# A change to a kernel

A Trainium2 kernel in raw Bass. Each change is traced through the code before it is run; then its result is given, and at the end why.

## The inputs

From the reference program:

~~~python
kernel_name = 'mk_hybrid_d1_jaxref_r8_621e21'
~~~

The reference program's inputs, by name, type and shape:

~~~text
L0_attn_a_q: float32 [4, 1024, 128]
L0_attn_a_w_qs: float32 [128, 1024]
L0_attn_a_w_ks: float32 [128, 1024]
L0_attn_a_w_vs: float32 [128, 1024]
L0_attn_a_w_rel_pos_k: float32 [192, 1024]
L0_attn_a_rel_embed_bias: float32 [1, 8, 1, 128]
L0_attn_a_rel_pos_bias: float32 [1, 8, 1, 128]
L0_attn_a_w_out: float32 [1024, 128]
L0_attn_a_b_out: float32 [128]
L0_attn_b_Wq: float32 [128, 128]
L0_attn_b_bq: float32 [128]
L0_attn_b_Wk: float32 [128, 8]
L0_attn_b_bk: float32 [8]
L0_attn_b_Wv: float32 [128, 8]
L0_attn_b_bv: float32 [8]
L0_attn_b_Wo: float32 [128, 128]
L0_attn_b_bo: float32 [128]
L0_ffn_Wg: float32 [8, 128]
L0_ffn_W1: float32 [8, 512, 128]
L0_ffn_b1: float32 [8, 512]
L0_ffn_Wo: float32 [128, 256]
L0_ffn_bo: float32 [128]
~~~

## The kernel

This version passes the check below. Parts that the changes do not touch are left out, as marked.

~~~python
import collections
import math
from contextlib import ExitStack
import numpy as np
import concourse.bass as bass
from concourse import mybir
from concourse.alu_op_type import AluOpType as ALU
F32 = mybir.dt.float32
F32R = mybir.dt.float32r
U32 = mybir.dt.uint32
I32 = mybir.dt.int32
ACT = mybir.ActivationFunctionType
AX = mybir.AxisListType.X
B, L, D = 4, 1024, 128
NT = B * L // 128
H, DK = 8, 128
NF = 96
E, FH = 8, 256
HB, DB = 16, 8
EPS_LN = 1e-5
EPS_TOPK = 1e-9
RW = 1152
NSP = 9
NP = 7
LATENCY = {"PE": 200, "ACT": 120, "DVE": 150, "POOL": 120, "DMA": 0}
SLACK = 4000.0
NEG = -1e30
NTI = H * NT
NQ = NTI // 4
NFT, NFL = 75, 64
NDUP = 128 - NFT
NFB = NFT + NFL - NDUP
NHC = B * H
LN_ORDER = [(0, 0), (0, 1), (1, 0), (0, 2), (1, 1), (0, 3), (1, 2), (1, 3), (2, 0), (2, 1), (3, 0), (2, 2), (3, 1), (2, 3),
            (3, 2), (3, 3)]
PARTS = ((0, 1), (2,), (3,)), ((0, 1), (2,))
PT = [[2 * L // 128 * len(p) + E - 1 for p in parts] for parts in PARTS]
PG = [[(t + 3) // 4 for t in row] for row in PT]
PP = [[(t + 1) // 2 for t in row] for row in PT]
MT = PT[0][0] + 1
ROWS = list(range(NT)), [n for k in range(8) for n in (3 * k, 3 * k + 1, 3 * k + 2, 24 + k)]
SC = float(DK) ** -0.5
SIGNALS = (
    "const b_masked w1_sub m_const "
    "d_rw d_rr d_w d_tab    d_late  d_bias d_wo  d_zero d_wb    d_out "
    "ln_t g_mm prod_mm u_mm ga_mm r_mm s_mm t_mm pv_mm out_mm xt_mm "
    "m_rmm m_tr m_mm m_ftr m_pmm m_dmm b_pmm b_vmm b_mmm b_nmt b_smm b_pvmm b_ot0 b_ot1 b_at b_omm "
    "ln_sd g_exp wg_hi ws_hi wc_hi tab_hi u_hi ga_hi xn_hi nat_hi "
    "r_act p_exp p_hi o_hi m_xhi m_sig m_wsum m_thi m_dsig w1_hi  b_whi  b_y b_yh b_keys b_exp b_os b_ahi "
    "dve_step ln_var ln_xn xn_lo nat_lo wg_lo w_mixed ws_lo wc_lo tab_lo x_bias "
    "u_lo ga_lo o_lo r_dve s_add p_lo r_inv x_add x_fin g_lg g_sub g_done "
    "m_hot m_rk m_map m_xd m_slot m_xlo m_gate m_dgate m_dsum m_sum m_tlo m_out w1_lo  b_wlo  b_init b_y2 b_vals b_max "
    "b_nm b_q2 b_ao0 b_ao1 b_alo b_out "
).split()
def splits(p):
    return lambda b, bank: [("ln_stats", p, b), ("ln_total", p, b), ("ln_scale", p, b, 0), ("ln_turn", p, b, 0, bank),
                            ("ln_scale", p, b, 1), ("ln_turn", p, b, 1, bank)]
def gates(g, b):
    return [(u, g, b) for u in ("gt_logits", "gt_best", "gt_place", "gt_share", "gt_combine")]
def ln_rank(p, b):
    return LN_ORDER.index((p, b))
def at(counts, f, part):
    return sum(counts[0]) * f + sum(counts[f][:part])
def part_of(f, n):
    return [n // 8 in p for p in PARTS[f]].index(True)
def rank(f, n):
    return NT * f + ROWS[f].index(n)
def place(f, b):
    part = part_of(f, 8 * b)
    return [("m_rank", f, b)] + ([("m_slot", f, part)] if b == PARTS[f][part][-1] else [])
def disp(f, part):
    return [("m_disp", f, n) for b in PARTS[f][part] for n in range(8 * b, 8 * b + 8)]
def plan_a():
    ln = splits(0)(0, 6)
    p = [("mix", 0), ("load", 1)] + ln[:3] + [("table", 0), ln[3], ("prod", 0, 7), ln[4], ("table", 1), ln[5]]
    p += [("u", 0, 0, 2), ("u", 0, 1, 3), ("copy", 0), ("g", 0, 4)]
    for t in range(3):
        p += [("r", t, 0), ("r", t, 1), ("r", t, 2), ("rout", t)]
        if t:
            p.append(("rin", t - 1))
# ... lines 81 to 148 left out
def last_norm(f):
    ln, gate = splits(2 * f + 1)(B - 1, 7), gates(f, B - 1)
    return [ln[:2], ln[2:3], ln[3:5], ln[5:], gate[:2], gate[2:4], gate[4:]]
def slot_pairs(f, first):
    groups = [(part, g) for part in range(len(PARTS[f])) for g in range(PG[f][part])]
    r, p = [], [("m_turn", f, 0, 0, 6), ("m_load", f, 0, 2)]
    for k, (part, g) in enumerate(groups):
        if k + 1 < len(groups):
            p.append(("m_turn", f, *groups[k + 1], 6))
            if k + 3 < len(groups):
                p.append(("m_load", f, *groups[k + 3]))
        for n in range(2 * g, min(2 * g + 2, PP[f][part])):
            j = len(r)
            r.append(p + [("m_mm", f, part, n, 2 * (j % 3 if j < first else j % 2)), ("m_store", f, part, n)])
            p = []
    return r
def back(f, k, fin, proj):
    r = [("m_sum", f, ROWS[f][k])] if k < NT and (f == 0 or ROWS[f][k] < 24) else []
    return r + [(u, f, ROWS[f][i], bank) for u, i, bank in (("m_fin", k - 1, fin), ("m_proj", k - 2, proj)) if 0 <= i < NT]
# ... lines 168 to 174 left out
    first, every = last[0] + 5, 1.1
    p, nb, early = [], 0, list(more[:6])
    for j, units in enumerate(slot_pairs(f, first)):
# ... lines 178 to 181 left out
        if nb > 10 and early:
            p.append(early.pop(0))
    p += [("m_gath", f, n) for n in range(8 * B - 8, 8 * B)]
    rest = [u for n in range(nb, NT + 2) for u in back(f, n, 3 + n % 2, 5)]
    rest.insert(len(rest) // 2, ("m_bias", f, B - 1))
    return p + spread(early + more[6:], rest + [("b_zero", 1)])
def plan_last():
    f, side = 1, dict(enumerate(last_norm(1) + [[("m_weigh",)]]))
    side.setdefault(10, []).append(("m_bias", 1, B - 1))
    side.setdefault(14, []).append(("m_bias", 1, 2))
    for part in range(2):
        side.setdefault(sum(PP[f][:part + 1]) - 1, []).extend(("m_gath", f, n) for b in PARTS[f][part] for n in range(8 * b, 8 * b + 8))
    first, p, k = PP[f][0] + 3, [], 0
    pairs = slot_pairs(f, first)
    def step(k, turn):
        r = [("m_dense", 24 + k // 4, k % 4, 2 * (turn % 2))] if k < NT else []
        return r + back(f, k, 7 - 3 * (k % 2), 5)
    turn = first
    for j, units in enumerate(pairs):
        if j >= first:
            units = [(*u[:4], 2 * (turn % 2)) if u[0] == "m_mm" else u for u in units]
            turn += 1
        p += units + side.pop(j, [])
        if j >= first:
            p += step(k, turn)
            k, turn = k + 1, turn + 1
    while k < NT + 2:
        p += step(k, turn)
        k, turn = k + 1, turn + 1
    return p
def spread(many, few, start=0):
    r, at = list(many[:start]), 0
    rest = many[start:]
    for i, m in enumerate(rest):
        r.append(m)
        upto = len(few) * (i + 1) // len(rest)
        r += few[at:upto]
        at = upto
    return r
def plan_b():
    def first(b):
        keys = [[("b_keys", b, half, q) for q in range(4)] for half in range(2)]
        return [("b_in", b, 4, 0), ("b_in", b, 4, 1), ("b_in2", b, 4, 0), ("b_in2", b, 4, 1)] + keys[0] + [
            ("b_in", b, 0, 0), ("b_in", b, 0, 1), ("b_in2", b, 0, 0), ("b_in2", b, 0, 1)] + keys[1] + [("b_vals", b)]
    def maxima(n):
        b, g = n // 4, n % 4
        return [("b_max", b, g, I, q, part) for I in range(7, -1, -1) for q in range(4) for part in range(1 + I // 4)]
    def heads(n):
        b, g = n // 4, n % 4
        return [(u, b, g, half) for u in ("b_in", "b_in2") for half in range(2)] if g else first(b) if b else []
    def shifts(n):
        return [("b_shift", n // 4, n % 4)] + [("b_shift2", n // 4, n % 4, half) for half in range(2)]
    def scores(n):
        b, g = n // 4, n % 4
        r, prev = [], []
        for ch in range(2):
            for J in range(4 * ch + 3, -1, -1):
                r += [("b_s", b, g, ch, J, q) for q in range(3)] + prev + [("b_s", b, g, ch, J, 3)]
                prev = [("b_pv", b, g, ch, J)] + ([("b_norm", b, g, ch)] if J == 0 else [])
        return r, prev
    def beside(b):
        r = (splits(3)(b - 1, 7) + gates(1, b - 1) + place(1, b - 1) if b else [])
        return r + (splits(2)(b + 1, 7) + [("xb_bias", b + 1)] if b + 1 < B else [("m_bias", 1, c) for c in PARTS[1][0]])
    lines, due = {}, {}
    def line(name, units, start, end):
        for i, u in enumerate(units):
            lines.setdefault(name, []).append(u)
            due[u] = start + (end - start) * (i + 0.5) / len(units)
# ... lines 250 to 345 left out
    def idle(u):
        f, here, lost = dict(free), {}, 0.0
        for i, (e, ns, need, make) in enumerate(steps(u)):
            ready = max([here.get(k, at_.get(k, 0.0)) for k in need] + [0.0])
            start = f["POOL"] if e == "DMA" else max(f[e], ready)
            if e == "PE" or i == 0 and e == "DVE":
                lost += start - f[e]
            f[e] = start + ns
            for k in make:
                here[k] = f[e] + LATENCY[e]
        return lost, f, here
# ... lines 357 to 381 left out
        _, f, here = idle(u)
# ... lines 383 to 391 left out
def mm3(e, out, lh, ll, rh, rl):
    e.matmul(out, lh, rh, start=True, stop=False)
    e.matmul(out, lh, rl, start=False, stop=False)
    return e.matmul(out, ll, rh, start=False, stop=True)
def over(ap, *pairs):
    return bass.AP(ap.tensor, ap.offset, [ap.ap[0], *[list(q) for q in pairs]])
class Program:
    def __init__(self, nc, dram):
        self.nc, self.dr = nc, dram
        self.ctx = ExitStack()
        with self.ctx as ctx:
            self.S = {n: ctx.enter_context(nc.semaphore(n)) for n in SIGNALS}
            self.d_x = [ctx.enter_context(nc.semaphore(f"d_x{b}")) for b in range(2)]
            self.d_rout = [ctx.enter_context(nc.semaphore(f"d_rout{i}")) for i in range(4)]
            self.d_rin = [ctx.enter_context(nc.semaphore(f"d_rin{i}")) for i in range(NSP)]
            self.d_copy = [ctx.enter_context(nc.semaphore(f"d_copy{i}")) for i in range(2)]
            self.d_spill = [ctx.enter_context(nc.semaphore(f"d_spill{i}")) for i in range(3)]
            self.d_fetch = [ctx.enter_context(nc.semaphore(f"d_fetch{i}")) for i in range(3)]
            self.d_w1 = [ctx.enter_context(nc.semaphore(f"d_w1_{k}")) for k in range(2)]
            self.memory()
            self.d_scat = [ctx.enter_context(nc.semaphore(f"d_scat{i}")) for i in range(2)]
            self.d_xs = [ctx.enter_context(nc.semaphore(f"d_xs{i}")) for i in range(2)]
            self.d_scat_last = ctx.enter_context(nc.semaphore("d_scat_last"))
            self.d_gs = [ctx.enter_context(nc.semaphore(f"d_gs{i}")) for i in range(4)]
            self.d_gath = [ctx.enter_context(nc.semaphore(f"d_gath{i}")) for i in range(NP)]
# ... lines 417 to 424 left out
    def memory(self):
        nc = self.nc
        keep = lambda n, s, d=F32: self.ctx.enter_context(nc.sbuf_tensor(n, s, d))
        self.ps = self.ctx.enter_context(nc.psum_tensor("ps", [128, 8, 512], F32))
# ... lines 429 to 444 left out
        with ExitStack() as c:
            st = lambda n, s, d=F32: c.enter_context(nc.sbuf_tensor("a_" + n, s, d))
# ... lines 447 to 449 left out
        with ExitStack() as c:
            self.w1st, self.w1r = (c.enter_context(nc.sbuf_tensor("a_" + n, [128, 2, 512], F32)) for n in ("w1st", "w1r"))
        self.share = []
        for skip in (3712, 2048):
            with ExitStack() as c:
                c.enter_context(nc.sbuf_tensor(f"a_skip{skip}", [128, skip], F32))
                self.share.append(c.enter_context(nc.sbuf_tensor(f"a_share{skip}", [128, 512], F32)))
        sb = lambda n, s, d=F32: self.ctx.enter_context(nc.sbuf_tensor("m_" + n, s, d))
# ... lines 458 to 462 left out
        self.tmp, self.rk = sb("tmp", [128, 320]), sb("rk", [128, B, 72])
# ... lines 464 to 468 left out
        self.xsd = [nc.dram_tensor(f"xsd{i}", (PT[0][i] * 128, 128), F32, kind="Internal").ap() for i in range(3)]
        self.gsd = [nc.dram_tensor(f"gsd{i}", (PT[0][i] * 128, FH), F32, kind="Internal").ap() for i in range(3)]
        with ExitStack() as c:
            sb = lambda n, s, d=F32: c.enter_context(nc.sbuf_tensor("a_" + n, s, d))
# ... lines 473 to 488 left out
            self.wsp = nc.dram_tensor("wsp", (H, 128, 1024), F32, kind="Internal").ap()
            self.rdr = nc.dram_tensor("rdr", (2, 512), F32, kind="Internal").ap()
            self.scr = nc.dram_tensor("scr", (4, 128, RW), F32, kind="Internal").ap()
# ... lines 492 to 494 left out
        sb = lambda n, s, d=F32: self.ctx.enter_context(nc.sbuf_tensor("r_" + n, s, d))
# ... lines 496 to 512 left out
        self.gg, self.sig, self.acc, self.th, self.tl = [], [], [], [], []
        self.gb = self.P[:, :, :].rearrange("p s (k n) -> p s k n", k=2)
        for f in range(2):
            with ExitStack() as c:
                buf = lambda n, s, d=F32: c.enter_context(nc.sbuf_tensor(f"m_{n}{f}", s, d))
                self.gg.append(buf("gg", [128, 4, 2, FH]))
                self.sig.append(buf("sig", [128, 3, 2, FH]))
                self.acc.append(buf("acc", [128, 2, FH]))
                self.th.append(buf("th", [128, 2, FH], F32R))
                self.tl.append(buf("tl", [128, 2, FH], F32R))
                if f == 0:
                    self.xn8 = buf("xn", [128, 8, 128])
                else:
                    self.dsig, self.dacc = buf("dsig", [128, 2, 2, FH]), buf("dacc", [128, 2, FH])
            self.K.append(sb(f"K{1 - f}", [128, 4, L], F32R))
            self.Q.append(sb(f"Q{1 - f}", [128, 4, L], F32R))
        self.K.reverse()
        self.Q.reverse()
    def bottom_row(self, e, out, name, sem, cs):
        v = self.dr[name][:, cs]
        e.dma_start(out[0:127, :], bass.AP(v.tensor, v.offset, [[0, 127], [1, cs.stop - cs.start]])).then_inc(sem, 16)
        e.dma_start(out[127:128, :], v[1:2, :]).then_inc(sem, 16)
    def sync(self, e):
        S, dr = self.S, self.dr
        xin = dr["q"].rearrange("(n p) d -> p n d", p=128)
        def weight_loads(h):
            hs = slice(128 * h, 128 * h + 128)
            for k, name in enumerate(("wq_t", "wk_t", "wv_t")):
                e.dma_start(self.wst[:, k, :], dr[name][hs, :]).then_inc(S["d_w"], 16)
            e.dma_start(self.gst[:, :, :], dr["wrel_t"][hs, :].rearrange("j (a f) -> j a f", a=2)).then_inc(S["d_w"], 16)
            e.dma_start(self.wx[:, 512:640], dr["w_out"][hs, :]).then_inc(S["d_w"], 16)
# ... lines 544 to 605 left out
        for plan in self.plans[1:]:
            for u in plan:
                if u[0] == "m_load":
                    self.load_rows(e, u)
                elif u[0] == "m_store":
# ... lines 611 to 613 left out
                    if f and part == 0 and n == 0:
                        e.wait_ge(S["m_sum"], NT)
                    rows = self.gsd[part][256 * n:256 * n + 128 * k, :].rearrange("(k p) d -> p k d", p=128)
                    e.dma_start(rows, self.gg[f][:, i % 4, 0:k, :]).then_inc(self.d_gs[i % 4], 16)
        xo = dr["out"].rearrange("(n p) d -> p n d", p=128)
        for b in range(B):
            e.wait_ge(S["m_out"], max(rank(1, n) for n in range(8 * b, 8 * b + 8)) + 1)
            e.dma_start(xo[:, 8 * b:8 * b + 8, :], self.x[:, 8 * b:8 * b + 8, :]).then_inc(S["d_out"], 16)
        e.wait_ge(S["d_out"], 16 * B)
    def load_rows(self, e, u):
        S = self.S
        _, f, part, g = u
# ... lines 626 to 636 left out
    def first_attention_done(self, e):
        S = self.S
        e.wait_ge(S["x_fin"], 2 * B)
        e.wait_ge(S["g_done"], B - 1)
        e.wait_ge(S["out_mm"], NQ)
        e.wait_ge(S["g_mm"], B - 1)
        e.wait_ge(S["g_exp"], B - 1)
        for t in range(NTI - 4, NTI):
            e.wait_ge(self.d_rout[t % 4], 16 * (t // 4 + 1))
    def gpsimd(self, e):
        S = self.S
# ... lines 648 to 686 left out
        for u in self.plans[1]:
# ... lines 688 to 706 left out
            elif u[0] == "b_zero":
                if u[1]:
                    e.wait_ge(S["m_ftr"], NT)
                    e.wait_ge(S["m_pmm"], NT)
                e.memset(self.K[u[1]][:, :, :].bitcast(F32), 0.0).then_inc(S["const"], 1)
            else:
# ... lines 713 to 715 left out
    def gpsimd_routed(self, e, u):
        S = self.S
        if u[0] == "m_disp":
# ... lines 719 to 732 left out
            for k in range(2):
                e.indirect_dma_start(self.xsd[part], bass.IndirectOffsetOnAxis(self.slot[:, k, n:n + 1], 0), rows,
                                     None).then_inc(sem, 16)
        elif u[0] == "m_gath":
            _, f, n = u
            i, part = NT * f + n, part_of(f, n)
            if n == 8 * PARTS[f][part][0]:
                end = at(PP, f, part + 1)
                for p in range(end - 4, end):
                    e.wait_ge(self.d_gs[p % 4], 16 * (p // 4 + 1))
            if i == 0:
                e.wait_ge(S["b_wlo"], 1)
            if i >= NP:
                e.wait_ge(S["m_sum"], rank(*divmod(i - NP, NT)) + 1 if n >= NP or f == 0 else NT)
            for k in range(2):
                e.indirect_dma_start(self.gb[:, i % NP, k, :], None, self.gsd[part],
                                     bass.IndirectOffsetOnAxis(self.slot[:, k, n:n + 1], 0)).then_inc(self.d_gath[i % NP], 16)
    def tensor(self, e):
        self.bank_free = {}
        self.expert = [e.alloc_register(f"expert{i}") for i in range(16)]
        self.tensor_attention_a(e)
        self.tensor_attention_b(e)
        for u in self.plans[2]:
            self.tensor_side(e, u)
    def tensor_side(self, e, u):
        S, ps, free = self.S, self.ps, self.bank_free
# ... lines 759 to 785 left out
    def rows_of(self, p, b, half):
        return self.xn8[:, 4 * half:4 * half + 4, :] if p == 1 and b == B - 1 else self.xn[:, :, :]
    def tensor_routed(self, e, u):
        S, ps, free = self.S, self.ps, self.bank_free
        if u[0] == "m_rank":
            _, f, b = u
            r = B * f + b + 1
            if r == 1:
                e.wait_ge(S["m_const"], 4)
            e.wait_ge(S["m_hot"], r)
            e.wait_ge(*free[7])
            e.matmul(ps[:, 7, 0:72], self.upper[:, :], self.both[:, :, :].rearrange("p n e -> p (n e)"), start=True, stop=False)
# ... lines 798 to 821 left out
                e.wait_ge(S["m_xlo"], at(PG, f, part) + n // 2 + 1)
            for t in range(2 * n, min(2 * n + 2, PT[f][part])):
                hb, cs = ps[:, bank + t % 2, :], slice(128 * (t % 4), 128 * (t % 4) + 128)
                e.wait_ge(*free[bank + t % 2])
                k = e.snap(self.expert[t % 16], min_val=0, max_val=E - 1)
                wh, wl = (w[:, bass.ds(k, 1), :].rearrange("p k n -> p (k n)") for w in (self.Wh, self.Wl))
                e.matmul(hb, self.sxh[:, s, cs], wh, start=True, stop=False)
                e.matmul(hb, self.sxh[:, s, cs], wl, start=False, stop=False)
                m = e.matmul(hb, self.sxl[:, s, cs], wh, start=False, stop=True)
                free[bank + t % 2] = S["m_gate"], i + 1
            m.then_inc(S["m_mm"], 1)
        elif u[0] == "m_dense":
            _, n, k, bank = u
            i, cs = 4 * (n - 24) + k, slice(L + 128 * (n - 24), L + 128 * (n - 24) + 128)
            if i == 0:
                e.wait_ge(S["xn_lo"], 2 * ln_rank(3, B - 1) + 2)
            for t in range(2):
                e.wait_ge(*free[bank + t])
                m = mm3(e, ps[:, bank + t, :], self.xh[:, cs], self.xl[:, cs], self.Wh[:, 2 * k + t, :], self.Wl[:, 2 * k + t, :])
                free[bank + t] = S["m_dgate"], i + 1
            m.then_inc(S["m_dmm"], 1)
        elif u[0] == "m_fin":
            _, f, n, bank = u
            i = rank(f, n)
            e.wait_ge(S["m_sum"], i + 1)
            e.wait_ge(*free[bank])
            acc = self.dacc[:, n % 2, :] if f and n >= 24 else self.acc[f][:, i % 2, :]
            for k in range(2):
                m = e.transpose(ps[:, bank, 128 * k:128 * k + 128], acc[:, 128 * k:128 * k + 128], self.ident[:, :])
            m.then_inc(S["m_ftr"], 1)
            free[bank] = S["m_tlo"], i + 1
        elif u[0] == "m_proj":
            _, f, n, bank = u
            i = rank(f, n)
            e.wait_ge(S["m_tlo"], i + 1)
            if i == 0:
                e.wait_ge(S["w1_lo"], E + 1)
            e.wait_ge(*free[bank])
            yb = ps[:, bank, 0:128]
# ... lines 861 to 867 left out
    def tensor_attention_a(self, e):
        S, ps, free = self.S, self.ps, self.bank_free
        xh, xl, ident = self.xh, self.xl, self.ident
        for u in self.plans[0]:
# ... lines 872 to 952 left out
            elif u[0] == "pv":
# ... lines 954 to 961 left out
                OB = ps[:, 6, :]
# ... lines 963 to 985 left out
    def tensor_attention_b(self, e):
        S, ps, free = self.S, self.ps, self.bank_free
# ... lines 988 to 990 left out
        for u in self.plans[1]:
            if u[0] == "b_in":
# ... lines 993 to 1000 left out
                nin += 1
                mm3(e, ps[:, 7, :], self.bwh[:, g, :], self.bwl[:, g, :], xh[:, cs], xl[:, cs]).then_inc(S["b_pmm"], 1)
                free[7] = S["b_y"], nin
            elif u[0] == "b_vals":
# ... lines 1005 to 1091 left out
    def scalar(self, e):
        self.scalar_attention_a(e)
        self.scalar_attention_b(e)
        for u in self.plans[2]:
            self.scalar_side(e, u)
    def scalar_side(self, e, u):
        S, ps = self.S, self.ps
# ... lines 1099 to 1101 left out
        elif u[0] == "ln_turn":
# ... lines 1103 to 1107 left out
            elif p == 2 and half == 0:
                e.wait_ge(S["g_mm"], b + 3)
            e.activation(self.xh[:, cs], ps[:, bank, :], ACT.Copy).then_inc(S["xn_hi"], 1)
            if p == 0:
                if b >= 2:
                    e.wait_ge(S["pv_mm"], 128 * (b - 1))
                e.activation(self.nath[:, b % 2, 4 * half:4 * half + 4, :], self.xn[:, :, :], ACT.Copy).then_inc(S["nat_hi"], 1)
        elif u[0] == "gt_place":
            _, g, b = u
# ... lines 1117 to 1119 left out
        elif u[0] == "m_turn":
# ... lines 1121 to 1123 left out
            if i >= 2:
                e.wait_ge(S["m_mm"], self.pairs_until(i - 2))
            e.activation(self.sxh[:, i % 2, 0:w], ps[:, bank, 0:w], ACT.Copy).then_inc(S["m_xhi"], 1)
        elif u[0] == "m_mm":
            _, f, part, n, bank = u
            i, k = at(PP, f, part) + n, min(2, PT[f][part] - 2 * n)
            if i == 0:
                self.first_attention_done(e)
            e.wait_ge(S["m_mm"], i + 1)
            if i >= 3:
                e.wait_ge(S["m_gate"], i - 2)
            e.activation(self.sig[f][:, i % 3, 0:k, :], ps[:, bank:bank + k, FH:512], ACT.Tanh, scale=0.5).then_inc(S["m_sig"], 1)
        elif u[0] == "m_dense":
            _, n, k, bank = u
            i = 4 * (n - 24) + k
            e.wait_ge(S["m_dmm"], i + 1)
            if i >= 2:
                if i % 4 == 1:
                    e.wait_ge(S["m_sum"], rank(1, n - 1) + 1)
                else:
                    e.wait_ge(S["m_dsum"], 3 * ((i - 2) // 4) + (i - 2) % 4 + 1)
            e.activation(self.dsig[:, i % 2, :, :], ps[:, bank:bank + 2, FH:512], ACT.Tanh, scale=0.5).then_inc(S["m_dsig"], 1)
        elif u[0] == "m_sum":
            _, f, n = u
            i = rank(f, n)
            k = NT * f + n
            e.wait_ge(self.d_gath[k % NP], 32 * (k // NP + 1))
            if i >= 2:
                e.wait_ge(S["m_ftr"], i - 1)
            e.activation(self.acc[f][:, i % 2, :], self.gb[:, k % NP, 0, :], ACT.Copy,
                         scale=self.pw[:, n, 0:1]).then_inc(S["m_wsum"], 1)
        elif u[0] == "m_fin":
            _, f, n, bank = u
            i = rank(f, n)
            e.wait_ge(S["m_ftr"], i + 1)
            if i >= 2:
                e.wait_ge(S["m_pmm"], i - 1)
            e.activation(self.th[f][:, i % 2, :], ps[:, bank, 0:FH], ACT.Copy).then_inc(S["m_thi"], 1)
    def pairs_until(self, group):
        f, g = divmod(group, sum(PG[0]))
        part = [g < sum(PG[f][:p + 1]) for p in range(3)].index(True)
        return at(PP, f, part) + min(2 * (g - sum(PG[f][:part])) + 2, PP[f][part])
    def scalar_weights(self, e, h):
        S = self.S
        if h:
            e.wait_ge(S["prod_mm"], h)
        e.wait_ge(S["w_mixed"], h + 1)
        e.activation(self.wsh[:, :], self.wx[:, :], ACT.Copy).then_inc(S["ws_hi"], 1)
    def scalar_attention_a(self, e):
        S, ps = self.S, self.ps
# ... lines 1174 to 1178 left out
        for u in self.plans[0]:
# ... lines 1180 to 1184 left out
            elif u[0] == "route":
                e.wait_ge(S["wg_lo"], 1)
                e.activation(self.wgh[:, :], self.wgs[:, :], ACT.Copy).then_inc(S["wg_hi"], 1)
            elif u[0] == "w1":
                k = u[1]
                if k < E:
                    e.wait_ge(S["w1_sub"], k + 1)
                    e.activation(self.Wh[:, k, :], self.w1st[:, k % 2, :], ACT.Copy).then_inc(S["w1_hi"], 1)
                else:
                    e.wait_ge(S["d_wo"], 16)
                    e.activation(self.oh[:, :, :].rearrange("p k d -> p (k d)"), self.w1st[:, k % 2, 0:256],
                                 ACT.Copy).then_inc(S["w1_hi"], 1)
            elif u[0] == "table":
                k, n = u[1], (128, NFB)[u[1]]
                e.wait_ge(S["d_tab"], 48)
                e.activation(self.cut[k], self.raw[k], ACT.Copy, scale=self.tmask[0:n, 2 * k:2 * k + 1]).then_inc(S["tab_hi"], 1)
            elif u[0] == "mix":
                self.scalar_weights(e, u[1])
            elif u[0] == "prod":
                _, h, bank = u
                e.wait_ge(S["prod_mm"], h + 1)
                if h >= 3:
                    e.wait_ge(self.d_spill[h % 3], 16 * (h // 3))
                e.activation(self.wc[:, h % 3, 0, :], ps[:, bank, :], ACT.Copy).then_inc(S["wc_hi"], 1)
            elif u[0] == "u":
                _, qd, side, bank = u
                e.wait_ge(S["u_mm"], 2 * qd + side + 1)
                e.activation(self.ua[:, qd % 2, side, :], ps[:, bank, :], ACT.Copy).then_inc(S["u_hi"], 1)
            elif u[0] == "g":
                _, qd, bank = u
                e.wait_ge(S["ga_mm"], qd + 1)
                e.activation(self.gah[:, qd % 2, :], ps[:, bank, :], ACT.Copy).then_inc(S["ga_hi"], 1)
            elif u[0] == "r" and u[2] != 1:
                _, t, k = u
# ... lines 1219 to 1221 left out
                e.activation(self.rt[:, t % 2, 384 * k:384 * k + 384], ps[:, (3 * t + k) % 2, 0:384],
                             ACT.Copy).then_inc(S["r_act"], 1)
            elif u[0] == "exp":
                t = u[1]
# ... lines 1226 to 1231 left out
            elif u[0] == "t":
                n = 8 * u[1] + u[2]
                e.wait_ge(S["t_mm"], n + 1)
                if n >= 2:
                    e.wait_ge(S["pv_mm"], n - 1)
                e.activation(self.Ph[:, n % 2, :], ps[:, 4 + n % 2, :], ACT.Copy).then_inc(S["p_hi"], 1)
            elif u[0] == "pv" and u[2] == 7:
                qd = u[1]
                e.wait_ge(S["pv_mm"], 8 * qd + 8)
                if qd:
                    e.wait_ge(S["out_mm"], qd)
                e.activation(self.osh[:, :], ps[:, 6, :], ACT.Copy).then_inc(S["o_hi"], 1)
    def scalar_attention_b(self, e):
        S, ps = self.S, self.ps
        nin = nst = 0
        for u in self.plans[1]:
            if u[0] == "b_prepare":
                e.wait_ge(S["d_wb"], 64)
                e.activation(self.bwh[:, :, :], self.pst, ACT.Copy).then_inc(S["b_whi"], 1)
                e.wait_ge(S["d_wb"], 64)
                e.activation(self.bvh[:, :], self.wvst[:, :], ACT.Copy).then_inc(S["b_whi"], 1)
            elif u[0] == "b_in":
                g, k = u[2], nin % 2
# ... lines 1255 to 1257 left out
                e.activation(self.y[:, k, :], ps[:, 7, :], ACT.Identity, bias=self.bq[:, g:g + 1],
                             scale=DB ** -0.5 if g < 4 else 1.0).then_inc(S["b_y"], 1)
                nin += 1
                e.wait_ge(S["b_y"], nin)
                e.activation(self.yh[:, k, :], self.y[:, k, :], ACT.Copy).then_inc(S["b_yh"], 1)
            elif u[0] == "b_keys":
                _, b, half, q = u
# ... lines 1265 to 1271 left out
                e.activation(self.K[b % 2][32 * q:32 * q + 32, q, os], self.yk[32 * q:32 * q + 32, half, :],
                             ACT.Copy).then_inc(S["b_keys"], 1)
            elif u[0] == "b_s":
                _, b, g, ch, J, q = u
# ... lines 1276 to 1278 left out
                if nst > NP and (nst - 1 - NP) % 4 == 0:
                    e.wait_ge(S["b_pvmm"], (nst - 1 - NP) // 4 + 1)
                elif nst == 1:
                    e.wait_ge(S["b_wlo"], 1)
                    e.wait_ge(S["m_sum"], NT)
                e.activation(self.P[:, pt, off:512], ps[:, bank, off:512], ACT.Exp).then_inc(S["b_exp"], 1)
            elif u[0] == "b_norm":
                _, b, g, ch = u
                e.wait_ge(S["b_pvmm"], 12 * (4 * b + g) + (4 if ch == 0 else 12))
                if 4 * b + g:
                    e.wait_ge(S[("b_ot0", "b_ot1")[ch]], 4 * b + g)
                e.activation(self.os_[:, ch, :], ps[:, 6, :], ACT.Copy).then_inc(S["b_os"], 1)
            elif u[0] == "b_out":
                _, b, half = u
                e.wait_ge(S["b_at"], 2 * b + half + 1)
                e.activation(self.ah[:, half, :], ps[:, 7, :], ACT.Copy).then_inc(S["b_ahi"], 1)
            else:
                self.scalar_side(e, u)
    def vector(self, e):
        self.steps = 0
        self.vector_attention_a(e)
        self.vector_attention_b(e)
        for u in self.plans[2]:
            self.vector_side(e, u)
    def step(self, i):
        i.then_inc(self.S["dve_step"], 1)
        self.steps += 1
    def vector_side(self, e, u):
        S, ps, x = self.S, self.ps, self.x
        if u[0] == "ln_stats":
            _, p, b = u
            if p == 0:
                e.wait_ge(self.d_x[min(b, 1)], 48 if b else 16)
            elif p == 1:
                e.wait_ge(S["x_fin"], 2 * b + 2)
# ... lines 1314 to 1320 left out
        elif u[0] == "ln_total":
# ... lines 1322 to 1326 left out
            e.wait_ge(S["dve_step"], self.steps)
            e.tensor_scalar(self.ve[:, :], mv[:, :, 1], EPS_LN, None, ALU.add).then_inc(S["ln_var"], 1)
        elif u[0] == "ln_scale":
            _, p, b, half = u
# ... lines 1331 to 1349 left out
        elif u[0] == "ln_turn":
            _, p, b, half, bank = u
            cs = slice(L * (b % 2) + 512 * half, L * (b % 2) + 512 * half + 512)
            e.wait_ge(S["xn_hi"], 2 * ln_rank(p, b) + half + 1)
            e.tensor_tensor(self.xl[:, cs], ps[:, bank, :], self.xh[:, cs].bitcast(F32), ALU.subtract).then_inc(S["xn_lo"], 1)
            if p == 0:
                ks = slice(4 * half, 4 * half + 4)
# ... lines 1357 to 1395 left out
        elif u[0] == "gt_combine":
# ... lines 1397 to 1406 left out
            if g:
                e.wait_ge(S["m_sum"], NT)
            for k in range(2):
                i = e.tensor_tensor(self.hot[:, k, ns, :], over(self.iota[:, :], (0, 8), (1, E)),
                                    over(self.if8[:, :, k], (2, 8), (0, E)), ALU.is_equal)
            self.step(i)
            e.tensor_scalar(self.pw[:, ns, :], self.pv2[:, :, :], 0.5, None, ALU.mult)
            e.tensor_tensor(self.csum[:, ns], self.pv2[:, :, 0], self.pv2[:, :, 1], ALU.add).then_inc(S["g_done"], 1)
            e.wait_ge(S["dve_step"], self.steps)
            e.tensor_tensor(self.both[:, 0:8, :], self.hot[:, 0, ns, :], self.hot[:, 1, ns, :], ALU.add).then_inc(S["m_hot"], 1)
        else:
            self.vector_routed(e, u)
    def vector_routed(self, e, u):
        S, ps, x = self.S, self.ps, self.x
        if u[0] == "m_rank":
            _, f, b = u
            e.wait_ge(S["m_rmm"], B * f + b + 1)
            e.tensor_copy(self.rk[:, b, :], ps[:, 7, 0:72]).then_inc(S["m_rk"], 1)
        elif u[0] == "m_slot":
            _, f, part = u
# ... lines 1427 to 1458 left out
            if f:
                e.wait_ge(S["m_mm"], at(PP, f, 0))
                e.wait_ge(S["m_sum"], NT * f)
            e.tensor_scalar(self.mapi[:, part, :], self.mapf[:, :], float(E - 1), None, ALU.min).then_inc(S["m_map"], 1)
            for k in range(2):
                for b in bs:
# ... lines 1465 to 1472 left out
        elif u[0] == "m_disp":
# ... lines 1474 to 1479 left out
            e.tensor_scalar(self.xd[:, i % 2, 0:127], x[:, n, 0:127], self.mv[:, 1 + b, n % 8, 0:1], self.rs[:, 1 + b, n % 8:n % 8 + 1],
                            ALU.subtract, ALU.mult).then_inc(S["m_xd"], 1)
        elif u[0] == "m_bias":
            _, f, b = u
# ... lines 1484 to 1498 left out
        elif u[0] == "m_mm":
# ... lines 1500 to 1502 left out
            if i >= 4:
                e.wait_ge(self.d_gs[i % 4], 16 * (i // 4))
            e.scalar_tensor_tensor(self.gg[f][:, i % 4, 0:k, :], self.sig[f][:, i % 3, 0:k, :], 1.0, ps[:, bank:bank + k, 0:FH],
                                   ALU.add, ALU.mult).then_inc(S["m_gate"], 1)
        elif u[0] == "m_weigh":
            ns, parts = slice(8 * B - 8, 8 * B), [self.tmp[:, 64 * k:64 * k + 64].rearrange("p (n e) -> p n e", e=E) for k in range(2)]
            e.wait_ge(S["dve_step"], self.steps)
            e.wait_ge(S["g_done"], 2 * B)
            for k in range(2):
                i = e.tensor_tensor(parts[k], self.hot[:, k, ns, :], over(self.pw[:, 8 * B - 8, k:k + 1], (2, 8), (0, E)), ALU.mult)
            self.step(i)
            e.wait_ge(S["dve_step"], self.steps)
            self.step(e.tensor_tensor(self.rk[:, B - 1, 0:64].rearrange("p (n e) -> p n e", e=E), parts[0], parts[1], ALU.add))
        elif u[0] == "m_dense":
            _, n, k, bank = u
            i = 4 * (n - 24) + k
            g, acc = self.dsig[:, i % 2, :, :], self.dacc[:, n % 2, :]
            e.wait_ge(S["m_dsig"], i + 1)
            e.scalar_tensor_tensor(g, g, 1.0, ps[:, bank:bank + 2, 0:FH], ALU.add, ALU.mult).then_inc(S["m_dgate"], 1)
            e.wait_ge(S["m_dgate"], i + 1)
            if k:
                e.wait_ge(S["m_dsum"], 3 * (n - 24) + k)
            else:
                e.wait_ge(S["dve_step"], self.steps)
                if n >= 26:
                    e.wait_ge(S["m_ftr"], rank(1, n - 2) + 1)
            for t in range(2):
                w = self.rk[:, B - 1, 8 * (n - 24) + 2 * k + t:8 * (n - 24) + 2 * k + t + 1]
                if k + t == 0:
                    m = e.tensor_scalar(acc, g[:, t, :], w, None, ALU.mult)
                else:
                    m = e.scalar_tensor_tensor(acc, g[:, t, :], w, acc, ALU.mult, ALU.add)
                if t == 0:
                    self.step(m)
                    e.wait_ge(S["dve_step"], self.steps)
            m.then_inc(S["m_sum" if k == 3 else "m_dsum"], 1)
        elif u[0] == "m_sum":
            _, f, n = u
            i = rank(f, n)
            e.wait_ge(S["m_wsum"], NT * f + n + 1)
            acc = self.acc[f][:, i % 2, :]
            e.scalar_tensor_tensor(acc, self.gb[:, (NT * f + n) % NP, 1, :], self.pw[:, n, 1:2], acc, ALU.mult, ALU.add).then_inc(S["m_sum"], 1)
        elif u[0] == "m_fin":
            _, f, n, bank = u
            i = rank(f, n)
            e.wait_ge(S["m_thi"], i + 1)
            e.tensor_tensor(self.tl[f][:, i % 2, :], ps[:, bank, 0:FH], self.th[f][:, i % 2, :].bitcast(F32),
                            ALU.subtract).then_inc(S["m_tlo"], 1)
        elif u[0] == "m_proj":
            _, f, n, bank = u
            e.wait_ge(S["dve_step"], self.steps)
            e.wait_ge(S["m_pmm"], rank(f, n) + 1)
            e.tensor_tensor(x[:, n, :], ps[:, bank, 0:128], x[:, n, :], ALU.add).then_inc(S["m_out"], 1)
    def vector_weights(self, e, h):
        S = self.S
# ... lines 1558 to 1582 left out
    def vector_attention_a(self, e):
        S, ps, x = self.S, self.ps, self.x
        for u in self.plans[0]:
            if u[0][0:3] in ("ln_", "gt_") or u[0][0:2] == "m_":
                self.vector_side(e, u)
            elif u[0] == "x_bias":
# ... lines 1589 to 1591 left out
                xs = x[:, 8 * b:8 * b + 8, :]
                e.tensor_tensor(xs, xs, over(self.bo[:, :], (0, 8), (1, 128)), ALU.add).then_inc(S["x_bias"], 1)
            elif u[0] == "route":
                e.wait_ge(S["d_late"], 80)
# ... lines 1596 to 1609 left out
            elif u[0] == "table":
                k, n = u[1], (128, NFB)[u[1]]
                e.wait_ge(S["tab_hi"], k + 1)
                e.scalar_tensor_tensor((self.fa, self.fb)[k][:, :], self.raw[k], self.tmask[0:n, 2 * k + 1:2 * k + 2],
                                       self.cut[k].bitcast(F32), ALU.mult, ALU.add).then_inc(S["tab_lo"], 1)
            elif u[0] == "mix":
                self.vector_weights(e, u[1])
# ... lines 1617 to 1643 left out
            elif u[0] == "s":
# ... lines 1645 to 1650 left out
                e.tensor_tensor_reduce(
                    out=w, in0=ps[:, 2:4, :].rearrange("p a n -> p (a n)"), in1=w, scale=-1.0, scalar=3e38,
                    op0=ALU.add, op1=ALU.min, accum_out=self.nm[:, t % 8:t % 8 + 1]).then_inc(S["s_add"], 1)
            elif u[0] == "tlow":
                n = 8 * u[1] + u[2]
# ... lines 1656 to 1665 left out
            elif u[0] == "out":
# ... lines 1667 to 1674 left out
                if first:
                    e.tensor_tensor(to.rearrange("p (k n) -> p k n", k=4), got, share, ALU.mult).then_inc(S["x_add"], 1)
                else:
                    self.step(e.tensor_tensor(got, got, share, ALU.mult))
                    e.wait_ge(S["dve_step"], self.steps)
                    e.wait_ge(S["x_add"], qd - 1)
                    e.tensor_tensor(to, ps[:, bank, :], to, ALU.add).then_inc(S["x_add"], 1)
            elif u[0] == "xt":
                _, b, half, bank = u
# ... lines 1684 to 1686 left out
                e.tensor_tensor(x[:, n0:n0 + 4, :], ps[:, bank, :].rearrange("p (k d) -> p k d", k=4), x[:, n0:n0 + 4, :],
                                ALU.add).then_inc(S["x_fin"], 1)
    def vector_attention_b(self, e):
        S, ps, x = self.S, self.ps, self.x
        nin = nmax = 0
        self.first_attention_done(e)
        for u in self.plans[1]:
            if u[0] == "b_prepare":
# ... lines 1695 to 1698 left out
                e.wait_ge(S["d_wb"], 64)
                e.tensor_scalar(self.bq[:, 0:4], self.bq[:, 0:4], DB ** -0.5, None, ALU.mult).then_inc(S["b_init"], 1)
                e.memset(self.NM[:, :, :, :], 0.0).then_inc(S["b_init"], 1)
                e.memset(self.V[:, :, :, :], 1.0).then_inc(S["b_init"], 1)
                e.memset(self.mx[:, :, :, :, :], NEG * 10).then_inc(S["b_init"], 1)
            elif u[0] == "xb_bias":
# ... lines 1705 to 1708 left out
                e.wait_ge(S["ln_xn"], 2 * ln_rank(2, b) + 2)
                e.tensor_tensor(xs, xs, over(self.bvo[:, 8:136], (0, 8), (1, 128)), ALU.add).then_inc(S["x_bias"], 1)
            elif u[0] == "b_in2":
                _, b, g, half = u
# ... lines 1713 to 1798 left out
def log_gamma(x):
    f = np.float32
    co = [676.520368121885098567009190444019, -1259.13921672240287047156078755283, 771.3234287776530788486528258894,
          -176.61502916214059906584551354, 12.507343278686904814458936853, -0.13857109526572011689554707,
          9.984369578019570859563e-6, 1.50563273514931155834e-7]
    z = (x - f(1)).astype(f)
    s = np.full_like(x, f(0.99999999999980993227684700473478))
    for i, c in enumerate(co):
        s = (s + f(c) / (z + f(i + 1))).astype(f)
    t = (f(7.5) + z).astype(f)
    lt = (f(math.log(7.5)) + np.log1p((z / f(7.5)).astype(f))).astype(f)
    return (((z + f(.5) - t / lt) * lt).astype(f) + (f(math.log(math.sqrt(2 * math.pi))) + np.log(s)).astype(f)).astype(f)
# ... lines 1811 to 1825 left out
def kernel(**inputs):
# ... lines 1827 to 1837 left out
    def rows(w):
        a = np.zeros(w.shape[:-1] + (32,), w.dtype)
        for k in range(3):
            a[..., 8 * k:8 * k + 8] = w
        return a
# ... lines 1843 to 1869 left out
    dram = {k: nc.dram_tensor(f"in_{k}", v.shape, mybir.dt.from_np(v.dtype), kind="ExternalInput").ap()
            for k, v in arrays.items()}
    dram["out"] = nc.dram_tensor("out_0", (B * L, D), F32, kind="ExternalOutput").ap()
# ... lines 1873 to 1876 left out
~~~

## The check

Each version is built for the chip and then run in the instruction-level simulator with its race detector on. The run must end, and the outputs must be finite and agree with the reference within bounds. A version can fail by a data race, a semaphore race, a deadlock, NaN or inf, wrong values, a read of memory that it has not written, or a refusal by the build. The simulator fills memory that was never written with NaN and refuses most reads of bytes that still belong to an earlier tile. The race detector takes semaphore waits and drains, with what follows from them, as order. Queue order serves between TensorE's matmuls and transposes, except in the row-tile case below; on another engine it does not order a compute instruction's write after an earlier compute instruction's read, whatever the distance. It also counts as data races, when nothing orders them, two engines on one PSUM bank and 32-partition quadrant, reads included; two matmuls from different row tiles of one tiling mode into one bank and quadrant; and two Pool instructions in which different Q7 cores both read or both write the same 16 partitions, the cores being counted from each operand's start partition. A wait on an engine's compute instruction covers its earlier compute instructions. Most reads of SBUF or PSUM bytes last written under another tensor's name are refused, padding included.

## Change 1, to the kernel above

~~~diff
--- before.py
+++ after.py
@@ -38,7 +38,8 @@
 PG = [[(t + 3) // 4 for t in row] for row in PT]
 PP = [[(t + 1) // 2 for t in row] for row in PT]
 MT = PT[0][0] + 1
-ROWS = list(range(NT)), [n for k in range(8) for n in (3 * k, 3 * k + 1, 3 * k + 2, 24 + k)]
+ROWS_LAST = [24, 25, 26, 0, 1, 2, 27, 3, 4, 5, 6, 28, 7, 8, 9, 10, 29, 11, 12, 13, 14, 30, 15, 16, 17, 18, 31, 19, 20, 21, 22, 23]
+ROWS = list(range(NT)), ROWS_LAST
 SC = float(DK) ** -0.5
 SIGNALS = (
     "const b_masked w1_sub m_const "
@@ -52,6 +53,8 @@
     "m_hot m_rk m_map m_xd m_slot m_xlo m_gate m_dgate m_dsum m_sum m_tlo m_out w1_lo  b_wlo  b_init b_y2 b_vals b_max "
     "b_nm b_q2 b_ao0 b_ao1 b_alo b_out "
 ).split()
+def scaled(i):
+    return min(2 * i + 3, 64)
 def splits(p):
     return lambda b, bank: [("ln_stats", p, b), ("ln_total", p, b), ("ln_scale", p, b, 0), ("ln_turn", p, b, 0, bank),
                             ("ln_scale", p, b, 1), ("ln_turn", p, b, 1, bank)]
@@ -191,23 +194,28 @@
     side.setdefault(14, []).append(("m_bias", 1, 2))
     for part in range(2):
         side.setdefault(sum(PP[f][:part + 1]) - 1, []).extend(("m_gath", f, n) for b in PARTS[f][part] for n in range(8 * b, 8 * b + 8))
-    first, p, k = PP[f][0] + 3, [], 0
-    pairs = slot_pairs(f, first)
-    def step(k, turn):
-        r = [("m_dense", 24 + k // 4, k % 4, 2 * (turn % 2))] if k < NT else []
-        return r + back(f, k, 7 - 3 * (k % 2), 5)
-    turn = first
-    for j, units in enumerate(pairs):
-        if j >= first:
+    begin, first, p = 13, PP[f][0] + 6, []
+    todo = [i for i in range(33)]
+    def dense(turn):
+        return [("m_dense", todo.pop(0), 2 * (turn % 2))] if todo else []
+    turn, k = begin, 0
+    for j, units in enumerate(slot_pairs(f, begin)):
+        if j >= begin:
             units = [(*u[:4], 2 * (turn % 2)) if u[0] == "m_mm" else u for u in units]
             turn += 1
         p += units + side.pop(j, [])
-        if j >= first:
-            p += step(k, turn)
-            k, turn = k + 1, turn + 1
+        if j >= begin:
+            p += dense(turn)
+            turn += 1
+        if j >= first or ROWS[f][k] >= 24 and 4 * (ROWS[f][k] - 24) + 4 < 33 - len(todo):
+            p += back(f, k, 7 - 3 * (k % 2), 5)
+            k += 1
     while k < NT + 2:
-        p += step(k, turn)
-        k, turn = k + 1, turn + 1
+        if todo and (k >= NT or k % 4 or 4 * (ROWS[f][k] - 24) + 4 >= 33 - len(todo)):
+            p += dense(turn)
+            turn += 1
+        p += back(f, k, 7 - 3 * (k % 2), 5)
+        k += 1
     return p
 def spread(many, few, start=0):
     r, at = list(many[:start]), 0
@@ -523,7 +531,7 @@
                 if f == 0:
                     self.xn8 = buf("xn", [128, 8, 128])
                 else:
-                    self.dsig, self.dacc = buf("dsig", [128, 2, 2, FH]), buf("dacc", [128, 2, FH])
+                    self.dsig, self.dacc = buf("dsig", [128, 4, 2, FH]), buf("dacc", [128, 2, 2, FH])
             self.K.append(sb(f"K{1 - f}", [128, 4, L], F32R))
             self.Q.append(sb(f"Q{1 - f}", [128, 4, L], F32R))
         self.K.reverse()
@@ -831,8 +839,10 @@
                 free[bank + t % 2] = S["m_gate"], i + 1
             m.then_inc(S["m_mm"], 1)
         elif u[0] == "m_dense":
-            _, n, k, bank = u
-            i, cs = 4 * (n - 24) + k, slice(L + 128 * (n - 24), L + 128 * (n - 24) + 128)
+            _, i, bank = u
+            if i == 4 * 8:
+                return
+            k, cs = i % 4, slice(L + 128 * (i // 4), L + 128 * (i // 4) + 128)
             if i == 0:
                 e.wait_ge(S["xn_lo"], 2 * ln_rank(3, B - 1) + 2)
             for t in range(2):
@@ -845,7 +855,7 @@
             i = rank(f, n)
             e.wait_ge(S["m_sum"], i + 1)
             e.wait_ge(*free[bank])
-            acc = self.dacc[:, n % 2, :] if f and n >= 24 else self.acc[f][:, i % 2, :]
+            acc = self.dacc[:, n % 2, 0, :] if f and n >= 24 else self.acc[f][:, i % 2, :]
             for k in range(2):
                 m = e.transpose(ps[:, bank, 128 * k:128 * k + 128], acc[:, 128 * k:128 * k + 128], self.ident[:, :])
             m.then_inc(S["m_ftr"], 1)
@@ -1134,15 +1144,23 @@
                 e.wait_ge(S["m_gate"], i - 2)
             e.activation(self.sig[f][:, i % 3, 0:k, :], ps[:, bank:bank + k, FH:512], ACT.Tanh, scale=0.5).then_inc(S["m_sig"], 1)
         elif u[0] == "m_dense":
-            _, n, k, bank = u
-            i = 4 * (n - 24) + k
-            e.wait_ge(S["m_dmm"], i + 1)
-            if i >= 2:
-                if i % 4 == 1:
-                    e.wait_ge(S["m_sum"], rank(1, n - 1) + 1)
-                else:
-                    e.wait_ge(S["m_dsum"], 3 * ((i - 2) // 4) + (i - 2) % 4 + 1)
-            e.activation(self.dsig[:, i % 2, :, :], ps[:, bank:bank + 2, FH:512], ACT.Tanh, scale=0.5).then_inc(S["m_dsig"], 1)
+            _, i, bank = u
+            if i < 32:
+                e.wait_ge(S["m_dmm"], i + 1)
+                if i >= 4:
+                    e.wait_ge(*((S["m_dsum"], 3 * (i // 4 - 1) + i % 4) if i % 4 else (S["m_dsig"], scaled(i - 4))))
+                e.activation(self.dsig[:, i % 4, :, :], ps[:, bank:bank + 2, FH:512], ACT.Tanh, scale=0.5).then_inc(S["m_dsig"], 1)
+            if i:
+                d, k = divmod(i - 1, 4)
+                e.wait_ge(S["m_dgate"], i)
+                e.wait_ge(S["m_hot"], 2 * B + 1)
+                if k == 0 and d >= 2:
+                    e.wait_ge(S["m_ftr"], rank(1, 24 + d - 2) + 1)
+                for t in range(2):
+                    c = 8 * d + 2 * k + t
+                    m = e.activation((self.dsig[:, (i - 1) % 4, t, :] if k else self.dacc[:, d % 2, t, :]),
+                                     self.dsig[:, (i - 1) % 4, t, :], ACT.Copy, scale=self.rk[:, B - 1, c:c + 1])
+                m.then_inc(S["m_dsig"], 1)
         elif u[0] == "m_sum":
             _, f, n = u
             i = rank(f, n)
@@ -1512,30 +1530,24 @@
                 i = e.tensor_tensor(parts[k], self.hot[:, k, ns, :], over(self.pw[:, 8 * B - 8, k:k + 1], (2, 8), (0, E)), ALU.mult)
             self.step(i)
             e.wait_ge(S["dve_step"], self.steps)
-            self.step(e.tensor_tensor(self.rk[:, B - 1, 0:64].rearrange("p (n e) -> p n e", e=E), parts[0], parts[1], ALU.add))
+            e.tensor_tensor(self.rk[:, B - 1, 0:64].rearrange("p (n e) -> p n e", e=E), parts[0], parts[1],
+                            ALU.add).then_inc(S["m_hot"], 1)
         elif u[0] == "m_dense":
-            _, n, k, bank = u
-            i = 4 * (n - 24) + k
-            g, acc = self.dsig[:, i % 2, :, :], self.dacc[:, n % 2, :]
-            e.wait_ge(S["m_dsig"], i + 1)
-            e.scalar_tensor_tensor(g, g, 1.0, ps[:, bank:bank + 2, 0:FH], ALU.add, ALU.mult).then_inc(S["m_dgate"], 1)
-            e.wait_ge(S["m_dgate"], i + 1)
-            if k:
-                e.wait_ge(S["m_dsum"], 3 * (n - 24) + k)
-            else:
-                e.wait_ge(S["dve_step"], self.steps)
-                if n >= 26:
-                    e.wait_ge(S["m_ftr"], rank(1, n - 2) + 1)
-            for t in range(2):
-                w = self.rk[:, B - 1, 8 * (n - 24) + 2 * k + t:8 * (n - 24) + 2 * k + t + 1]
-                if k + t == 0:
-                    m = e.tensor_scalar(acc, g[:, t, :], w, None, ALU.mult)
-                else:
-                    m = e.scalar_tensor_tensor(acc, g[:, t, :], w, acc, ALU.mult, ALU.add)
-                if t == 0:
-                    self.step(m)
-                    e.wait_ge(S["dve_step"], self.steps)
-            m.then_inc(S["m_sum" if k == 3 else "m_dsum"], 1)
+            _, i, bank = u
+            if i < 32:
+                g = self.dsig[:, i % 4, :, :]
+                e.wait_ge(S["m_dsig"], max(1, 2 * i))
+                e.scalar_tensor_tensor(g, g, 1.0, ps[:, bank:bank + 2, 0:FH], ALU.add, ALU.mult).then_inc(S["m_dgate"], 1)
+            d, k = divmod(i - 1, 4)
+            if k and i:
+                acc = self.dacc[:, d % 2, :, :]
+                e.wait_ge(S["m_dsig"], scaled(i - 1))
+                if k > 1:
+                    e.wait_ge(S["m_dsum"], 3 * d + k - 1)
+                e.tensor_tensor(acc, acc, self.dsig[:, (i - 1) % 4, :, :], ALU.add).then_inc(S["m_dsum"], 1)
+                if k == 3:
+                    e.wait_ge(S["m_dsum"], 3 * d + 3)
+                    e.tensor_tensor(acc[:, 0, :], acc[:, 0, :], acc[:, 1, :], ALU.add).then_inc(S["m_sum"], 1)
         elif u[0] == "m_sum":
             _, f, n = u
             i = rank(f, n)
~~~

### Trace

1. Hunks in order.
- `ROWS[1]` becomes the literal `ROWS_LAST`, which changes `rank(1, n)` and every m_sum, m_ftr, m_tlo and m_out count built on it.
- New `scaled(i)` gives a value of m_dsig.
- `plan_last`: `begin` = 13, `first` = PP+6, 33 dense units `("m_dense", i, bank)`, and a new pacing of `back`.
- Memory: dsig goes from 2 to 4 slots, and dacc gains a half axis.
- PE: the dense unit is renumbered and unit 32 returns at once; m_fin reads `dacc[:, n % 2, 0, :]`.
- ACT: tanh on four slots, then a scaling of gate i-1 by rk.
- DVE: m_weigh increments m_hot instead of dve_step; dense becomes gate i, the add for i-1, and a final add that increments m_sum.

2. Space and aliasing. For f=1: gg 8 KiB, sig 6, acc 2, th 2, tl 2, dsig 4·2·256·4 = 8, dacc 2·2·256·4 = 4, in all 32 KiB. K0 and Q0, placed from the same base after the stack is released, take 16 + 16 = 32 KiB, so the peak does not grow. The first dsig write follows `e.wait_ge(S["m_dmm"], i + 1)`, and that wait covers the PE's earlier instructions, its batch-2 reads among them. The writers of Q0 lie in left-out lines. dacc is first written by the k=0 scaling for t=0 and t=1, so both halves exist before the adds read them.

3. Does m_dsig count as `scaled` says? Only ACT increments it. Unit 0: tanh 0 gives 1. Unit 1: tanh gives 2, scale 0 gives 3. Unit i: tanh gives 2i, scale i-1 gives 2i+1. Unit 32 has no tanh, so scale 31 gives 64. `min(2 * i + 3, 64)` yields 3 for i=0, 43 for i=20 and 64 for i=31. The gate's `max(1, 2 * i)` gives 1, 2, 4. All agree.

4. Is dsig slot reuse ordered? Tanh 5 overwrites slot 1 and waits for m_dsum ≥ 3·0+1, the add of step 1. Tanh 4 waits for m_dsig ≥ scaled(0) = 3, the k=0 scaling, which moved the data to dacc. Tanh 31 waits for 3·6+3 = 21, row d=6's k=3 add. Each is the slot's last reader. Within a slot, the gate waits for tanh and the scaling waits for `S["m_dgate"], i`. The weights wait for m_hot ≥ 9: eight gt_combine increments, then m_weigh. Whether m_bias relies on the dve_step increment that m_weigh lost is in left-out lines.

5. PSUM: the gate of unit i reads its banks only after tanh i has finished, and `free[bank + t] = S["m_dgate"], i + 1` holds back the next matmul there. Unit 32 touches no bank. ACT and DVE are never in one bank here without that wait.

6. m_sum is now raised for row 24+d inside dense unit 4d+4 (`divmod(i - 1, 4)` with k=3), while the other rows raise it in their own `m_sum` unit from `back`. Every consumer of a count above NT uses `rank(f, n) + 1` of the row it waits for. Is the DVE order of those increments exactly ROWS_LAST? The plan needs running. PT[1] = 39, 23; PP[1] = 20, 12; 32 pairs; first = 26. Dense index at pair j is j-13.
- j=17: dense 4 (row 24), then `back(0)`, which emits nothing.
- j=21: dense 8 (row 25), `back(1)`. j=25: dense 12 (row 26), `back(2)`.
- j=26, 27, 28: rows 0, 1, 2 as k = 3, 4, 5.
- j=29: dense 16 (row 27), k=6. Position 6 of the list is 27, so this agrees.
- j=30, 31: rows 3, 4 (k = 7, 8), dense 17, 18. The loop ends with k=9 and 19 dense units issued.

7. The while loop. k=9: `k % 4` is 1, so dense 19, then row 5. k=10: `k % 4` is 2, so dense 20 goes out before `back(10)`. Dense 20 has d=4, k=3: its final add raises m_sum for row 28. Only afterwards does `back(10)` issue `m_sum` for row 6. ROWS_LAST has 6 at position 10 and 28 at position 11. The two increments are swapped. f=0 gave 32 and positions 0 to 9 gave 10, so increment 43 is row 28's and 44 is row 6's.

8. Who trusts 43? At k=11 the plan issues dense 21 and m_fin of position 10, row 6, with rank 42: `e.wait_ge(S["m_sum"], i + 1)` is m_sum ≥ 43, which row 28's add already satisfies. PE then transposes `self.acc[f][:, 0, :]`, while row 6's `scalar_tensor_tensor` into that slot comes later on DVE.

9. Could another PE wait close this? Dense 21 waits for m_dgate ≥ 20, gate 19, in an earlier DVE unit. Bank 4's free entry is m_tlo of position 8, issued at k=9. The m_proj of position 8 waits for that same m_tlo and, through bank 5, for an earlier m_out. All precede row 6's sum on DVE. The m_proj of position 9, whose m_tlo does follow row 6's sum, comes after the transpose on PE. Nothing printed orders the read after the write.

10. Further places. The gather for row 13 waits for `rank(1, 6) + 1` = 43 and refills the gb slot that row 6's sum still reads: the same swap again. k=15 issues dense 24 (row 29) before row 10, although 10 stands at position 15: a second swap. Rows 30 (dense 28 at k=21) and 31 (dense 32 at k=26) fall in place.

11. Deadlock? The scaling of dense 4d+1 waits for m_ftr of row 24+d-2. Dense 9 (j=22) needs the fin issued at j=21; dense 21 (k=11) needs position 6, issued at j=30; dense 29 (k=22) needs position 16, issued at k=17. Each fin is issued earlier, so no cycle appears. Because m_sum has a single incrementing engine, the swap is not a semaphore race either: the wait is met by a definite increment, only the wrong one.

12. Weighing. The dsig, dacc and PSUM protocols hold. The swap of rows 6 and 28 is fixed in the plan and leaves the PE read of acc slot 0 unordered with the ACT and DVE writes for row 6; the gb refill suffers likewise. Stale values could follow, but the detector should report the missing order first. The forecast is a data race.

Verdict before the run: it fails with a data race (chance of passing: 4 in 100).

### Result

The version failed with a data race.

~~~text
RaceCondition: Single-core race (core 0)
READ(m_acc1) without proper synchronization with prior op WRITE(m_acc1) which is DVE instruction #4602, but this READ is only synchronized with DVE instructions through #4601.
Prior Instruction I-37671 : DVE TensorScalarPtr wait:S[m_wsum]>=39 out=[dt.float32@m_acc1_set:[[512, 128], [1, 256]]] in=[dt.float32@r_P_set+1792:[[3584, 128], [1, 256]], dt.float32@m_pw_set+13:[[64, 128], [1, 1]], dt.float32@m_acc1_set:[[512, 128], [1, 256]]] op0=AluOpType.mult reverse0=False op1=AluOpType.add reverse1=False apply_transpose=False is_tensor_scalar_addr=False is_scalar_tensor_tensor=True is_tensor_tensor_scan=False negate_second_output=False  update:S[m_sum]++1
Current Instruction I-21887 :  PE Matmult wait:S[m_tlo]>=41 out=[dt.float32@ps_set+2048:[[4096, 128], [1, 128]]] in=[dt.float32@ident_set:[[128, 128], [1, 128]], dt.float32@m_acc1_set:[[512, 128], [1, 128]]] start_tensor_calc=True stop_tensor_calc=True is_transpose=True tile_size=(128, 128) tile_position=(0, 0) 
~~~

## Trying a fix

Steps 7 and 8 found this: m_pw_set+13 and m_wsum>=39 mark row 6's sum, DVE #4602; the read of m_acc1 is synchronized through #4601. Step 10 has the twin, rows 10 and 29. `ROWS_LAST` must match DVE's order; correcting it mends every `rank` wait and keeps the pacing.

~~~diff
--- before.py
+++ after.py
@@ -39,5 +39,5 @@
 PP = [[(t + 1) // 2 for t in row] for row in PT]
 MT = PT[0][0] + 1
-ROWS_LAST = [24, 25, 26, 0, 1, 2, 27, 3, 4, 5, 6, 28, 7, 8, 9, 10, 29, 11, 12, 13, 14, 30, 15, 16, 17, 18, 31, 19, 20, 21, 22, 23]
+ROWS_LAST = [24, 25, 26, 0, 1, 2, 27, 3, 4, 5, 28, 6, 7, 8, 9, 29, 10, 11, 12, 13, 14, 30, 15, 16, 17, 18, 31, 19, 20, 21, 22, 23]
 ROWS = list(range(NT)), ROWS_LAST
 SC = float(DK) ** -0.5
~~~

Dense 20 still falls at k=10 and now raises position 10; row 6 follows at k=11. Dense 24 falls at k=15, row 10 at k=16, where no dense is due. Rows 30 and 31 keep k=21 and k=26. Transposes and gathers then wait for their own sums, and every m_ftr wait is still fed earlier. The space is unchanged. The risk is a later fault, in left-out lines, that this race hid. Chance of passing: 90 in 100.

The patched version passed the check.

The run confirms the forecast: with `ROWS_LAST` in DVE's order the check passes, and no hidden fault showed. The patched version was not run on a chip. The patch cures the fault. Each `rank` count now names its own row's sum. A gather waits for the sum that last reads its `gb` slot, row 13's for row 6's, and rows 10 and 29 are in order too, though no run tested these alone. No part of the change is given up, and no further place shows in the printed lines.

## Why change 1 failed

A count names an event only if the increments arrive in the order that `rank` assumes. Here two kinds of unit raise `m_sum`, the dense final add and the gathered row's sum, so the list and the plan's issue order on DVE have to agree. Before the change, step 4m+3 held the dense unit that ended row 24+m, and `ROWS` put that row at position 4m+3, so the orders agreed.

A chip could be harmed: by the overview page of the Trainium skill, engines synchronize only through semaphores, so PE could transpose an unfinished row 6 (not run).

The trace in hindsight. The trace's forecast was right. Steps 7 and 8 decided it, with the exact pair of row 6's sum and position 10's transpose, and step 9 rightly ruled out the printed `m_tlo` wait as an order.

The swaps of step 10 recount correctly: for row 13's gather 45-7 = 38 is row 6, and dense 24 comes at k=15. No run shows either as a failure of its own; the patched version has neither.

Steps 2 and 4 left the writers of Q0 and the lost `dve_step` increment to left-out lines. The patched version keeps that layout and that `m_weigh` and passes, so neither fails the check.

To carry over. When a change re-paces a plan in which more than one kind of unit increments one semaphore, list the increments in issue order and compare them with the rank table that the waits use, trip by trip, the tail loop included.
